# A change to a kernel

A Trainium2 kernel in Tile for eight cores. Each change is traced through the code before it is run; then its result is given, and at the end why.

## The inputs

From the reference program:

~~~python
kernel_name = 'mk_vit_tower_d2_tok_img1024_r4_cc9b58'
~~~

The reference program's inputs, by name, type and shape, before any split over the cores:

~~~text
x: bfloat16 [128, 3, 64, 64]
L0_tok_W: bfloat16 [256, 768]
L0_tok_b: bfloat16 [256]
L0_tok_pos_emb: bfloat16 [16, 256]
L0_attn_W_attn: bfloat16 [256, 768]
L0_attn_b_attn: bfloat16 [768]
L0_attn_W_proj: bfloat16 [256, 256]
L0_attn_b_proj: bfloat16 [256]
L0_ffn_gate_w: bfloat16 [8, 256]
L0_ffn_gate_b: bfloat16 [8]
L0_ffn_w0: bfloat16 [8, 512, 256]
L0_ffn_b0: bfloat16 [8, 512]
L0_ffn_w1: bfloat16 [8, 512, 256]
L0_ffn_b1: bfloat16 [8, 512]
L0_ffn_w2: bfloat16 [8, 256, 512]
L0_ffn_b2: bfloat16 [8, 256]
L1_attn_W_qkv: bfloat16 [256, 768]
L1_attn_b_qkv: bfloat16 [768]
L1_attn_W_proj: bfloat16 [256, 256]
L1_attn_b_proj: bfloat16 [256]
L1_ffn_Wr: bfloat16 [256, 9]
L1_ffn_Wg: bfloat16 [9, 256, 704]
L1_ffn_Wu: bfloat16 [9, 256, 704]
L1_ffn_Wd: bfloat16 [9, 704, 256]
~~~

## The kernel

This version passes the check below.

~~~python
import numpy as np
import ml_dtypes
from concourse import mybir
from concourse import bass
from concourse.kernels.custom_comms.mesh import tile_mesh_allgather_device
BF = mybir.dt.bfloat16
F16 = mybir.dt.float16
F32 = mybir.dt.float32
ALU = mybir.AluOpType
ACT = mybir.ActivationFunctionType
AX = mybir.AxisListType
CORES = ("core_a", "core_b", "hbm")
GROUPS = [list(range(8))]
def input_shard_spec():
    return {
        "x": (CORES, None, None, None),
        "L0_ffn_w0": (CORES, None, None),
        "L0_ffn_w1": (CORES, None, None),
        "L0_ffn_w2": (CORES, None, None),
    }
def _consts():
    bf = ml_dtypes.bfloat16
    p = np.arange(128)
    ident = np.eye(128, dtype=np.float32)
    mask = np.repeat((p[:, None] // 16 == np.arange(8)[None, :]).astype(np.float32), 16, axis=1)
    sel = np.zeros((128, 128), np.float32)
    for n in range(16):
        sel[n] = p % 16 == n
    sel[16] = 1.0
    q = p % 16
    k = np.arange(16)
    causal = np.where(k[None, :] > q[:, None], -1e30, 0.0)
    alibi = np.zeros((128, 2, 16), np.float32)
    for m in range(2):
        h = p // 16 + 8 * m
        slope = 2.0 ** -(h + 1.0)
        alibi[:, m] = np.where(k[None, :] > q[:, None], -1e30, 4.0 * slope[:, None] * (k[None, :] - q[:, None]))
    rot = np.zeros((128, 16, 128), np.float32)
    freqs = 10000.0 ** (-2.0 * np.arange(8) / 16)
    for t in range(16):
        for c in range(0, 128, 2):
            a = t * freqs[(c % 16) // 2]
            cs, sn = np.cos(a), np.sin(a)
            rot[c, t, c] = cs
            rot[c + 1, t, c] = -sn
            rot[c, t, c + 1] = sn
            rot[c + 1, t, c + 1] = cs
    packed = np.concatenate([ident, sel, alibi.reshape(128, 32), causal.astype(np.float32)], axis=1).astype(bf)
    return packed, np.concatenate([ident, mask], axis=1).astype(np.float16), rot.reshape(128, 2048).astype(np.float16)
def kernel(tc, ins, outs):
    nc = tc.nc
    out = outs[0]
    packed_np, p16_np, rot_np = _consts()
    packed_d = nc.inline_tensor(packed_np, name="packed_consts")
    p16_d = nc.inline_tensor(p16_np, name="p16_consts")
    rot_d = nc.inline_tensor(rot_np, name="rot_const")
    with tc.block(name="body", schedule_with_timeline_sim=True):
        with tc.sbuf_pool(name="w", bufs=1) as wp, tc.sbuf_pool(name="s", bufs=2) as sp, tc.psum_pool(name="ps", bufs=1) as pp:
            packed = wp.tile([128, 304], BF, name="packed")
            nc.scalar.dma_start(out=packed[:], in_=packed_d[:, :])
            xt = wp.tile([128, 3, 512], BF, name="xt", tag="qbd0")
            nc.sync.dma_start(out=xt[:], in_=ins["x"][:, :, :, :].flatten().rearrange("(j p f) -> p j f", j=3, p=128))
            wtok = wp.tile([128, 2, 768], BF, name="wtok", tag="pbd0")
            nc.scalar.dma_start(out=wtok[:], in_=ins["L0_tok_W"][:, :].rearrange("(a p) f -> p a f", p=128))
            wn_ = wp.tile([128, 3072], BF, name="wn_", tag="w8")
            w0n = wn_[:, 0:1024].rearrange("p (a d) -> p a d", a=4)
            w1n = wn_[:, 1024:2048].rearrange("p (a d) -> p a d", a=4)
            w2n = wn_[:, 2048:3072].rearrange("p (a d) -> p a d", a=2)
            nc.sync.dma_start(out=w1n, in_=ins["L0_ffn_w1"][0].rearrange("(a p) d -> p a d", p=128))
            nc.sync.dma_start(out=w0n, in_=ins["L0_ffn_w0"][0].rearrange("(a p) d -> p a d", p=128))
            nc.sync.dma_start(out=w2n, in_=ins["L0_ffn_w2"][0].rearrange("(a p) h -> p a h", p=128))
            oneh = wp.tile([8, 8, 128], F16, name="oneh")
            neghalf = wp.tile([128, 1], F32, name="neghalf")
            nc.gpsimd.memset(neghalf[:], -0.5)
            warm = wp.tile([128, 1], F32, name="warm")
            nc.scalar.activation(warm[:], neghalf[:], ACT.Exp)
            p16 = wp.tile([128, 256], F16, name="p16")
            nc.sync.dma_start(out=p16[:], in_=p16_d[:, :])
            ident = packed[:, 0:128]
            sel = packed[:, 128:256]
            alibi = packed[:, 256:288].rearrange("p (m k) -> p m k", m=2)
            causal = packed[:, 288:304]
            id16 = p16[:, 0:128]
            mask = p16[:, 128:256].rearrange("p (a b) -> p a b", a=8)
            posb = wp.tile([128, 256], BF, name="posb")
            nc.vector.memset(posb[:], 0.0)
            nc.gpsimd.dma_start(out=posb[0:16], in_=ins["L0_tok_pos_emb"][:, :])
            nc.gpsimd.dma_start(out=posb[16:17], in_=ins["L0_tok_b"][:].rearrange("(a f) -> a f", a=1))
            wqkv = [wp.tile([128, 2, 768], BF, name=f"wqkv{l}") for l in range(2)]
            wproj = [wp.tile([128, 2, 256], BF, name=f"wproj{l}") for l in range(2)]
            nc.sync.dma_start(out=wqkv[0][:], in_=ins["L0_attn_W_attn"][:, :].rearrange("(a p) f -> p a f", p=128))
            nc.sync.dma_start(out=wproj[0][:], in_=ins["L0_attn_W_proj"][:, :].rearrange("(a p) f -> p a f", p=128))
            rowsb = wp.tile([128, 2, 768], BF, name="rowsb")
            nc.vector.memset(rowsb[:], 0.0)
            ones1 = wp.tile([128, 128], BF, name="ones1")
            nc.vector.memset(ones1[:], 0.0)
            nc.vector.memset(ones1[0:1], 1.0)
            gb = wp.tile([128, 8], BF, name="gb")
            nc.vector.memset(gb[:], 0.0)
            bpr = wp.tile([1, 2, 256], BF, name="bpr")
            brows = wp.tile([66, 128], BF, name="brows")
            brv = [brows[64:66], wp.tile([2, 128], BF, name="brow1")[:]]
            gw = wp.tile([8, 256], BF, name="gw")
            b2 = wp.tile([128, 256], BF, name="b2")
            nc.gpsimd.memset(b2[:], 0.0)
            cwTs = [wp.tile([128, 128], F16, name=f"cwT{g}") for g in range(2)]
            for g in range(2):
                nc.gpsimd.memset(cwTs[g][:], 0.0)
            def small_loads(l, q):
                nm, pj = (("L0_attn_b_attn", "L0_attn_b_proj"), ("L1_attn_b_qkv", "L1_attn_b_proj"))[l]
                q.dma_start(out=rowsb[0:1, l, 0:512], in_=ins[nm][0:512].rearrange("(a f) -> a f", a=1))
                q.dma_start(out=brv[l], in_=ins[nm][512:768].rearrange("(c p) -> c p", p=128))
                q.dma_start(out=bpr[0:1, l], in_=ins[pj][:].rearrange("(a f) -> a f", a=1))
            small_loads(0, nc.gpsimd)
            nc.gpsimd.dma_start(out=brows[0:32], in_=ins["L0_ffn_b0"][:, :].rearrange("e (c p) -> (e c) p", p=128))
            nc.gpsimd.dma_start(out=brows[32:64], in_=ins["L0_ffn_b1"][:, :].rearrange("e (c p) -> (e c) p", p=128))
            nc.sync.dma_start(out=gw[:], in_=ins["L0_ffn_gate_w"][:, :])
            nc.gpsimd.dma_start(out=gb[0:1], in_=ins["L0_ffn_gate_b"][:].rearrange("(a f) -> a f", a=1))
            nc.sync.dma_start(out=b2[0:8], in_=ins["L0_ffn_b2"][:, :])
            wr = wp.tile([128, 2, 9], BF, name="wr")
            rot = wp.tile([128, 16, 128], F16, name="rot")
            wg = wp.tile([128, 2, 6336], BF, name="wg")
            wu = wp.tile([128, 2, 6336], BF, name="wu")
            wd = wp.tile([128, 50, 256], BF, name="wd")
            wz = wp.tile([128, 4, 256], BF, name="wz")
            nc.vector.memset(wz[0:64], 0.0)
            def load_l1():
                gt = wp.tile([1, 16], BF, name="gt")
                gate = nc.sync.dma_start(out=gt[:], in_=wTa[0:1, 0, 0:16])
                def ld(dst, src):
                    nc.sync.dma_start(out=dst, in_=src)
                with tc.issue_after(gate.ins):
                    ld(wqkv[1][:], ins["L1_attn_W_qkv"][:, :].rearrange("(a p) f -> p a f", p=128))
                    small_loads(1, nc.sync)
                    ld(rot[:], rot_d[:, :].rearrange("p (t f) -> p t f", t=16))
                    ld(wproj[1][:], ins["L1_attn_W_proj"][:, :].rearrange("(a p) f -> p a f", p=128))
                    ld(wr[:], ins["L1_ffn_Wr"][:, :].rearrange("(a p) e -> p a e", p=128))
                    wdf = ins["L1_ffn_Wd"][:, :, :].rearrange("e h d -> (e h) d")
                    for e in range(9):
                        o = 704 * e
                        ld(wg[:, :, o:o + 704], ins["L1_ffn_Wg"][e].rearrange("(a p) f -> p a f", p=128))
                        ld(wu[:, :, o:o + 704], ins["L1_ffn_Wu"][e].rearrange("(a p) f -> p a f", p=128))
                        if e % 2 == 0:
                            c0 = 11 * e // 2
                            n = min(11, 49 - c0)
                            ld(wd[:, c0:c0 + n], wdf[128 * c0:128 * (c0 + n)].rearrange("(a p) d -> p a d", p=128))
                            if e < 8:
                                r = 704 * (e + 1)
                                ld(wz[64:128, e // 2], wdf[r:r + 64])
                            else:
                                ld(wd[0:64, 49], wdf[6272:6336])
            def pbank(shape, dt, tag, bufs):
                return pp.tile(shape, dt, name="p_" + tag, tag=tag, bufs=bufs)
            marks = {}
            def layernorm_T(g, key, bank):
                def S_(shape, dt, name):
                    return sp.tile(shape, dt, name=name, tag=name + key, bufs=1)
                st = S_([128, 6], F32, "st")
                nc.vector.bn_stats(st[:], h[g][:])
                mv = S_([128, 2], F32, "mv")
                nc.vector.bn_aggr(mv[:], st[:])
                rs = S_([128, 1], F32, "rs")
                ve = S_([128, 1], F32, "ve")
                nc.gpsimd.tensor_scalar(ve[:], mv[:, 1:2], 1e-5, None, ALU.add)
                nc.gpsimd.tensor_tensor(rs[:], ve[:], neghalf[:], ALU.pow)
                xn = S_([128, 256], F16, "xn")
                nc.vector.tensor_scalar(xn[:], h[g][:], mv[:, 0:1], rs[:], ALU.subtract, ALU.mult)
                pt = pbank([128, 2, 128], F16, bank, 1)
                for c in range(2):
                    nc.tensor.transpose(pt[:, c], xn[:, 128 * c:128 * c + 128], id16)
                xnT = S_([128, 2, 128], F16, "xnT")
                nc.vector.tensor_copy(xnT[:], pt[:])
                return xnT
            def attention(l, g):
                def S_(shape, dt, name):
                    return sp.tile(shape, dt, name=name, tag=f"{name}a{g}", bufs=1)
                W = wqkv[l]
                xnT = layernorm_T(g, f"a{g}", f"m{g}")
                ps = pbank([128, 4, 128], F32, f"m{g}", 1)
                for j in range(4):
                    biased = l == 1 or j < 2
                    if biased:
                        nc.tensor.matmul(ps[:, j], rowsb[:, l, 128 * j:128 * j + 128], ones1[:], start=True, stop=False)
                    for c in range(2):
                        nc.tensor.matmul(ps[:, j], W[:, c, 128 * j:128 * j + 128], xnT[:, c], start=c == 0 and not biased, stop=c == 1)
                qk = S_([128, 4, 128], F16, "qk")
                nc.vector.tensor_copy(qk[:, 0:2], ps[:, 0:2])
                nc.scalar.copy(qk[:, 2:4], ps[:, 2:4])
                if l == 1:
                    ps = pbank([128, 4, 8, 16], F32, f"m{g}", 1)
                    for t in range(16):
                        nc.tensor.matmul(
                            ps[:, :, :, t], rot[:, t], qk[:].rearrange("p j (i t) -> p j i t", t=16)[:, :, :, t],
                            start=True, stop=True, skip_group_check=True,
                        )
                    qk = S_([128, 4, 128], F16, "qr")
                    nc.vector.tensor_copy(qk[:, 0:2], ps[:, 0:2].rearrange("p j i t -> p j (i t)"))
                    nc.scalar.copy(qk[:, 2:4], ps[:, 2:4].rearrange("p j i t -> p j (i t)"))
                qbd = wp.tile([128, 2, 8, 8, 16], F16, name="qbd", tag=f"qbd{g}")
                for m in range(2):
                    nc.vector.tensor_tensor(
                        qbd[:, m],
                        qk[:, m].rearrange("p (i q) -> p i q", q=16).unsqueeze(2).broadcast_to([128, 8, 8, 16]),
                        mask.unsqueeze(1).broadcast_to([128, 8, 8, 16]), ALU.mult,
                    )
                V = S_([128, 16, 17], F16, "V")
                nc.gpsimd.memset(V[:, :, 16:17], 1.0)
                pv = pbank([128, 16, 16], F32, f"m{g}", 1)
                for c in range(2):
                    nc.tensor.matmul(pv[:].rearrange("p a b -> p (a b)"), xnT[:, c], W[:, c, 512:768], start=c == 0, stop=c == 1)
                nc.scalar.copy(V[:, :, 0:16], pv[:])
                S = pbank([128, 2, 8, 16], F32, f"m{g}", 1)
                bm = alibi.unsqueeze(2).broadcast_to([128, 2, 8, 16]) if l == 0 else causal.unsqueeze(1).broadcast_to([128, 16, 16])
                nc.tensor.matmul(S[:], ident, bm, start=True, stop=False, skip_group_check=True)
                for m in range(2):
                    for i in range(8):
                        marks[f"s{l}{g}"] = nc.tensor.matmul(S[:, m, i], qbd[:, m, i].rearrange("p a b -> p (a b)"), qk[:, 2 + m, 16 * i:16 * i + 16], start=False, stop=True, skip_group_check=True).ins
                Sv = S[:].rearrange("p m i k -> p (m i) k")
                mx = S_([128, 16], F32, "mx")
                nc.vector.tensor_reduce(mx[:], Sv, AX.X, ALU.max)
                sc = S_([128, 16, 16], F32, "sc")
                nc.vector.tensor_tensor(sc[:], Sv, mx[:].unsqueeze(2).broadcast_to([128, 16, 16]), ALU.subtract)
                P = S_([128, 256], F16, "P")
                nc.scalar.activation(P[:], sc[:].rearrange("p a b -> p (a b)"), ACT.Exp, scale=0.25)
                if l == 0 and g == 1:
                    nc.scalar.activation(warm[:], P[:, 0:1], ACT.Silu)
                pt = pbank([128, 2, 128], F16, f"m{g}", 1)
                for m in range(2):
                    nc.tensor.transpose(pt[:, m], P[:, 128 * m:128 * m + 128], id16)
                PT = S_([128, 256], F16, "PT")
                nc.vector.tensor_copy(PT[:], pt[:].rearrange("p a b -> p (a b)"))
                pbd = wp.tile([128, 16, 8, 16], F16, name="pbd", tag=f"pbd{g}")
                for m in range(2):
                    nc.vector.tensor_tensor(
                        pbd[:, 8 * m:8 * m + 8],
                        PT[:, 128 * m:128 * m + 128].rearrange("p (h q) -> p h q", q=16).unsqueeze(2).broadcast_to([128, 8, 8, 16]),
                        mask.unsqueeze(1).broadcast_to([128, 8, 8, 16]), ALU.mult,
                    )
                O = pbank([128, 16, 17], F32, f"m{g}", 1)
                for hh in range(16):
                    nc.tensor.matmul(O[:, hh], pbd[:, hh].rearrange("p a b -> p (a b)"), V[:, hh], start=True, stop=True, skip_group_check=True)
                ri = S_([128, 16], F32, "ri")
                nc.vector.reciprocal(ri[:], O[:, :, 16])
                On = S_([128, 256], F16, "On")
                nc.vector.tensor_tensor(On[:].rearrange("p (a b) -> p a b", b=16), O[:, :, 0:16], ri[:].unsqueeze(2).broadcast_to([128, 16, 16]), ALU.mult)
                pt2 = pbank([128, 2, 128], F16, f"m{g}", 1)
                for c in range(2):
                    nc.tensor.transpose(pt2[:, c], On[:, 128 * c:128 * c + 128], id16)
                oT = S_([128, 2, 128], F16, "oT")
                nc.scalar.copy(oT[:], pt2[:])
                ps = pbank([128, 256], F32, f"m{g}", 1)
                nc.tensor.matmul(ps[:], ones1[:], rowsb[:, l, 512:768], start=True, stop=False)
                for c in range(2):
                    nc.tensor.matmul(ps[:], oT[:, c], wproj[l][:, c], start=False, stop=c == 1)
                nc.vector.tensor_tensor(h[g][:], h[g][:], ps[:], ALU.add)
            def router(lg_ps, E, S_):
                lg = S_([128, E], F32, "lg")
                nc.vector.tensor_copy(lg[:], lg_ps)
                m8 = S_([128, 8], F32, "m8")
                nc.vector.max(m8[:], lg[:])
                df = S_([128, 1], F32, "df")
                nc.vector.tensor_tensor(df[:], m8[:, 0:1], m8[:, 1:2], ALU.subtract)
                th = S_([128, 1], F32, "th")
                nc.scalar.activation(th[:], df[:], ACT.Tanh, scale=0.5)
                wd_ = S_([128, 1], F32, "wd_")
                nc.vector.tensor_scalar(wd_[:], th[:], -0.5, 0.5, ALU.mult, ALU.add)
                t1 = S_([128, E], F32, "t1")
                nc.vector.tensor_scalar(t1[:], lg[:], m8[:, 0:1], th[:], ALU.is_ge, ALU.mult)
                t2 = S_([128, E], F32, "t2")
                nc.vector.tensor_scalar(t2[:], lg[:], m8[:, 1:2], None, ALU.is_ge)
                cw = S_([128, E], F32, "cw")
                nc.vector.scalar_tensor_tensor(cw[:], t1[:], wd_[:], t2[:], ALU.add, ALU.mult)
                return cw
            def ffn0(g):
                def S_(shape, dt, name):
                    return sp.tile(shape, dt, name=name, tag=f"{name}f{g}", bufs=1)
                xnT = layernorm_T(g, f"f{g}", "r")
                ps = pbank([128, 8], F32, "r", 1)
                nc.tensor.matmul(ps[:], ones1[:], gb[:], start=True, stop=False)
                for c in range(2):
                    nc.tensor.matmul(ps[:], xnT[:, c], gwT[:, c], start=False, stop=c == 1)
                cw = router(ps[:], 8, S_)
                cwh = S_([128, 8], F16, "cwh")
                nc.vector.tensor_copy(cwh[:], cw[:])
                pt = pbank([8, 128], F16, "r", 1)
                nc.tensor.transpose(pt[:], cwh[:], id16)
                cwT = cwTs[g]
                nc.vector.tensor_copy(cwT[0:8], pt[:])
                cwB = wp.tile([128, 8, 128], F16, name="cwB", tag=("w8", "wtm")[g])
                for q in range(2):
                    ps = pbank([128, 4, 128], F32, "r", 1)
                    for s in range(4):
                        nc.tensor.matmul(ps[:, s], oneh[:, 4 * q + s], cwT[0:8], start=True, stop=True, skip_group_check=True)
                    nc.scalar.copy(cwB[:, 4 * q:4 * q + 4], ps[:])
                yield
                po = pbank([128, 256], F32, "o", 1)
                nc.tensor.matmul(po[:], cwT[:], b2[:], start=True, stop=False)
                for e in range(8):
                    act = wp.tile([128, 4, 128], F16, name="act", tag="act", bufs=5)
                    p0 = pbank([128, 4, 128], F32, "x", 4)
                    p1 = pbank([128, 4, 128], F32, "x", 4)
                    for j, ps in ((0, p1), (1, p0)):
                        for hc in range(4):
                            for c in range(2):
                                o = 1024 * j + 512 * c + 128 * hc
                                marks[f"f0{g}"] = nc.tensor.matmul(ps[:, hc], wTa[:, e, o:o + 128], xnT[:, c], start=c == 0, stop=c == 1).ins
                    sl = sp.tile([128, 4, 128], F16, name="sl4", bufs=3)
                    for hc in range(4):
                        nc.scalar.activation(sl[:, hc], p1[:, hc], ACT.Silu, bias=biasT[:, 32 + 4 * e + hc:33 + 4 * e + hc])
                    for hc in range(4):
                        nc.vector.scalar_tensor_tensor(act[:, hc], p0[:, hc], biasT[:, 4 * e + hc:4 * e + hc + 1], sl[:, hc], ALU.add, ALU.mult)
                    nc.gpsimd.tensor_tensor(act[:], act[:], cwB[:, e].unsqueeze(1).broadcast_to([128, 4, 128]), ALU.mult)
                    for hc in range(4):
                        nc.tensor.matmul(po[:], act[:, hc], wTb[:, e, 256 * hc:256 * hc + 256], start=False, stop=e == 7 and hc == 3)
                nc.vector.tensor_tensor(h[g][:], h[g][:], po[:], ALU.add)
            def ffn1(g):
                def S_(shape, dt, name):
                    return sp.tile(shape, dt, name=name, tag=f"{name}f{g}", bufs=1)
                xnT = layernorm_T(g, f"f{g}", "r")
                ps = pbank([128, 9], F32, "r", 1)
                for c in range(2):
                    nc.tensor.matmul(ps[:], xnT[:, c], wr[:, c], start=c == 0, stop=c == 1)
                cw = router(ps[:], 9, S_)
                yield
                po = None
                for u in range(13):
                    n = 4 if u < 12 else 2
                    act = wp.tile([128, 4, 128], F16, name="act", tag="act", bufs=5)
                    p0 = pbank([128, 4, 128], F32, "x", 4)
                    p1 = pbank([128, 4, 128], F32, "x", 4)
                    for wt, ps in ((wg, p1), (wu, p0)):
                        for s in range(n):
                            f = 4 * u + s
                            M = min(128, 6336 - 128 * f)
                            for c in range(2):
                                marks[f"f1{g}"] = nc.tensor.matmul(ps[0:M, s], wt[:, c, 128 * f:128 * f + M], xnT[:, c], start=c == 0, stop=c == 1).ins
                    sl = sp.tile([128, 4, 128], F16, name="sl4", bufs=3)
                    for a, b, M in ((0, n, 128),) if u < 12 else ((0, 1, 128), (1, 2, 64)):
                        nc.scalar.activation(sl[0:M, a:b], p1[0:M, a:b], ACT.Silu)
                        nc.vector.tensor_tensor(act[0:M, a:b], p0[0:M, a:b], sl[0:M, a:b], ALU.mult)
                    for s in range(n):
                        f = 4 * u + s
                        r = f % 11
                        e = 2 * (f // 11)
                        if r == 0:
                            po = pbank([128, 256], F32, "o", 1)
                        if r == 5:
                            nc.tensor.matmul(po[:], act[0:64, s], wd[0:64, f], start=False, stop=True)
                            nc.vector.scalar_tensor_tensor(h[g][:], po[:], cw[:, e:e + 1], h[g][:], ALU.mult, ALU.add)
                            if e < 8:
                                po = pbank([128, 256], F32, "o", 1)
                                nc.tensor.matmul(po[:], act[:, s], wz[:, e // 2], start=True, stop=False)
                        else:
                            nc.tensor.matmul(po[:], act[:, s], wd[:, f], start=r == 0, stop=r == 10)
                            if r == 10:
                                nc.vector.scalar_tensor_tensor(h[g][:], po[:], cw[:, e + 1:e + 2], h[g][:], ALU.mult, ALU.add)
            xp = wp.tile([128, 3, 4, 128], BF, name="xp", tag="qbd1")
            for j in range(3):
                nc.vector.tensor_copy(
                    xp[:, j].rearrange("p x (a b) -> p x a b", a=8),
                    xt[:, j].rearrange("p (a x b) -> p x a b", a=8, x=4),
                )
            pTs = wp.tile([128, 3, 2, 256], BF, name="pTs", tag="pbd1")
            wTs = wp.tile([128, 6, 256], BF, name="wTs")
            for nx in range(4):
                tmp = pbank([128, 3, 128], BF, "x", 4)
                for j in range(3):
                    nc.tensor.transpose(tmp[:, j], xp[:, j, nx], ident)
                tv = tmp[:].rearrange("p a b -> p (a b)").rearrange("p (i c y a) -> p c i y a", i=16, c=3, y=4)
                for c in range(3):
                    eng = nc.vector.tensor_copy if c != 1 else nc.scalar.copy
                    eng(pTs[:, c].rearrange("p a (i y x) -> p x i y a", y=4, x=4)[:, nx], tv[:, c])
            for f in range(3):
                tmp = pbank([128, 2, 2, 128], BF, "x", 4)
                for s in range(2):
                    for a in range(2):
                        nc.tensor.transpose(tmp[:, s, a], wtok[:, a, 128 * (2 * f + s):128 * (2 * f + s) + 128], ident)
                eng = nc.vector.tensor_copy if f % 2 else nc.scalar.copy
                eng(wTs[:, 2 * f:2 * f + 2].rearrange("p a b -> p (a b)"), tmp[:].rearrange("p s a b -> p (s a b)"))
            h = [wp.tile([128, 256], F32, name=f"h{g}") for g in range(2)]
            for g in range(2):
                ps = pbank([128, 256], F32, f"m{g}", 1)
                for f in range(6):
                    nc.tensor.matmul(ps[:], pTs[:, f // 2, f % 2, 128 * g:128 * g + 128], wTs[:, f], start=f == 0, stop=False)
                nc.tensor.matmul(ps[:], sel, posb[:], start=False, stop=True)
                nc.vector.tensor_copy(h[g][:], ps[:])
            wTm = wp.tile([128, 2048], BF, name="wTm", tag="wtm")
            wTn = wp.tile([128, 1024], BF, name="wTn")
            for j, wn in enumerate((w1n, w0n)):
                for c in range(2):
                    tmp = pbank([128, 4, 128], BF, "x", 4)
                    for a in range(4):
                        nc.tensor.transpose(tmp[:, a], wn[:, a, 128 * c:128 * c + 128], ident)
                    eng = nc.vector.tensor_copy if c else nc.scalar.copy
                    eng(wTm[:, 1024 * j + 512 * c:1024 * j + 512 * c + 512], tmp[:].rearrange("p a b -> p (a b)"))
            for hh in range(2):
                tmp = pbank([128, 2, 2, 128], BF, "x", 4)
                for s in range(2):
                    for a in range(2):
                        k = 2 * hh + s
                        nc.tensor.transpose(tmp[:, s, a], w2n[:, a, 128 * k:128 * k + 128], ident)
                eng = nc.vector.tensor_copy if hh else nc.scalar.copy
                eng(wTn[:, 512 * hh:512 * hh + 512], tmp[:].rearrange("p s a b -> p (s a b)"))
            wTa = wp.tile([128, 8, 2048], BF, name="wTa")
            wTb = wp.tile([128, 8, 1024], BF, name="wTb")
            with tc.collective(replica_groups=GROUPS, shared_outs=[wTa[:], wTb[:]], sems=2) as cc:
                ia = cc.remote_dma_broadcast_einops(wTa[:], wTm[:], remote_sem=cc.sems[0], repeat="R p f -> S p R f")
                ib = cc.remote_dma_broadcast_einops(wTb[:], wTn[:], remote_sem=cc.sems[1], repeat="R p f -> S p R f")
                cc.wait_inc(cc.sems[0], ia, acquire=[wTa[:]])
                cc.wait_inc(cc.sems[1], ib, acquire=[wTb[:]])
            load_l1()
            biasT = wp.tile([128, 66], F32, name="biasT")
            bvT = wp.tile([128, 4], BF, name="bvT")
            tb = pbank([128, 66], BF, "r", 1)
            tc.keep_in_program_order(nc.tensor.transpose(tb[:], brows[:], ident[0:66, 0:66]))
            nc.vector.tensor_copy(biasT[:], tb[:])
            nc.vector.tensor_copy(bvT[:, 0:2], tb[:, 64:66])
            gwT = wp.tile([128, 2, 8], BF, name="gwT")
            tg = pbank([128, 2, 8], BF, "r", 1)
            for c in range(2):
                nc.tensor.transpose(tg[:, c], gw[:, 128 * c:128 * c + 128], ident[0:8, 0:8])
            nc.vector.tensor_copy(gwT[:], tg[:])
            def out_bias(l):
                if l:
                    tv = pbank([128, 2], BF, "r", 1)
                    nc.tensor.transpose(tv[:], brv[1], ident[0:2, 0:2])
                    nc.vector.tensor_copy(bvT[:, 2:4], tv[:])
                ps = pbank([1, 256], F32, "r", 1)
                for c in range(2):
                    nc.tensor.matmul(ps[:], bvT[:, 2 * l + c:2 * l + c + 1], wproj[l][:, c], start=c == 0, stop=c == 1)
                nc.vector.tensor_tensor(rowsb[0:1, l, 512:768], ps[:], bpr[0:1, l], ALU.add)
            f0 = [ffn0(g) for g in range(2)]
            f1 = [ffn1(g) for g in range(2)]
            out_bias(0)
            attention(0, 0)
            nc.vector.tensor_copy(oneh[:], id16[0:8, 0:8].unsqueeze(2).broadcast_to([8, 8, 128]))
            next(f0[0])
            with tc.issue_after(marks["s00"]):
                attention(0, 1)
            next(f0[1])
            next(f0[0], None)
            out_bias(1)
            attention(1, 0)
            next(f1[0])
            with tc.issue_after(marks["f00"]):
                next(f0[1], None)
            attention(1, 1)
            next(f1[1])
            of = out[:, :, :].rearrange("(r g i) n d -> g (i n) r d", r=8, g=2)
            def emit(g):
                hb = wp.tile([128, 256], BF, name=f"hb{g}")
                nc.vector.tensor_copy(hb[:], h[g][:])
                allh = wp.tile([128, 8, 256], BF, name=f"allh{g}", tag=f"qbd{g}")
                tile_mesh_allgather_device(tc, allh[:], hb[:], "R p f -> S p R f", replica_groups=GROUPS)
                nc.sync.dma_start(out=of[g], in_=allh[:])
            next(f1[0], None)
            emit(0)
            with tc.issue_after(marks["f10"]):
                next(f1[1], None)
            emit(1)
~~~

## The check

Each version is built for the chip and then run in the instruction-level simulator with its race detector on. The run must end, and the outputs must be finite and agree with the reference within bounds. A version can fail by a data race, a semaphore race, a deadlock, NaN or inf, wrong values, a read of memory that it has not written, or a refusal by the build. The simulator fills memory that was never written with NaN and refuses most reads of bytes that still belong to an earlier tile. Tile gives a tile its slot at its first write; tiles of one tag take their slots in the order in which the code first writes them, while other ready work may be reordered; a deadlock over slots is found when the kernel is built.

## Change 1, to the kernel above

~~~diff
--- before.py
+++ after.py
@@ -11,6 +11,7 @@
 AX = mybir.AxisListType
 CORES = ("core_a", "core_b", "hbm")
 GROUPS = [list(range(8))]
+SLOTS = 64
 def input_shard_spec():
     return {
         "x": (CORES, None, None, None),
@@ -46,7 +47,9 @@
             rot[c, t, c + 1] = sn
             rot[c + 1, t, c + 1] = cs
     packed = np.concatenate([ident, sel, alibi.reshape(128, 32), causal.astype(np.float32)], axis=1).astype(bf)
-    return packed, np.concatenate([ident, mask], axis=1).astype(np.float16), rot.reshape(128, 2048).astype(np.float16)
+    tri = (p[:, None] < p[None, :]).astype(np.float32)
+    slots = np.tile(np.arange(SLOTS) - 1000.0, (128, 1))
+    return packed, np.concatenate([ident, mask, tri, slots], axis=1).astype(np.float16), rot.reshape(128, 2048).astype(np.float16)
 def kernel(tc, ins, outs):
     nc = tc.nc
     out = outs[0]
@@ -69,12 +72,11 @@
             nc.sync.dma_start(out=w1n, in_=ins["L0_ffn_w1"][0].rearrange("(a p) d -> p a d", p=128))
             nc.sync.dma_start(out=w0n, in_=ins["L0_ffn_w0"][0].rearrange("(a p) d -> p a d", p=128))
             nc.sync.dma_start(out=w2n, in_=ins["L0_ffn_w2"][0].rearrange("(a p) h -> p a h", p=128))
-            oneh = wp.tile([8, 8, 128], F16, name="oneh")
             neghalf = wp.tile([128, 1], F32, name="neghalf")
             nc.gpsimd.memset(neghalf[:], -0.5)
             warm = wp.tile([128, 1], F32, name="warm")
             nc.scalar.activation(warm[:], neghalf[:], ACT.Exp)
-            p16 = wp.tile([128, 256], F16, name="p16")
+            p16 = wp.tile([128, 384 + SLOTS], F16, name="p16")
             nc.sync.dma_start(out=p16[:], in_=p16_d[:, :])
             ident = packed[:, 0:128]
             sel = packed[:, 128:256]
@@ -82,6 +84,8 @@
             causal = packed[:, 288:304]
             id16 = p16[:, 0:128]
             mask = p16[:, 128:256].rearrange("p (a b) -> p a b", a=8)
+            tri = p16[:, 256:384]
+            slots = p16[:, 384:384 + SLOTS]
             posb = wp.tile([128, 256], BF, name="posb")
             nc.vector.memset(posb[:], 0.0)
             nc.gpsimd.dma_start(out=posb[0:16], in_=ins["L0_tok_pos_emb"][:, :])
@@ -92,6 +96,8 @@
             nc.sync.dma_start(out=wproj[0][:], in_=ins["L0_attn_W_proj"][:, :].rearrange("(a p) f -> p a f", p=128))
             rowsb = wp.tile([128, 2, 768], BF, name="rowsb")
             nc.vector.memset(rowsb[:], 0.0)
+            ones16 = wp.tile([128, 128], F16, name="ones16")
+            nc.vector.memset(ones16[:], 1.0)
             ones1 = wp.tile([128, 128], BF, name="ones1")
             nc.vector.memset(ones1[:], 0.0)
             nc.vector.memset(ones1[0:1], 1.0)
@@ -119,11 +125,11 @@
             nc.sync.dma_start(out=b2[0:8], in_=ins["L0_ffn_b2"][:, :])
             wr = wp.tile([128, 2, 9], BF, name="wr")
             rot = wp.tile([128, 16, 128], F16, name="rot")
-            wg = wp.tile([128, 2, 6336], BF, name="wg")
-            wu = wp.tile([128, 2, 6336], BF, name="wu")
-            wd = wp.tile([128, 50, 256], BF, name="wd")
-            wz = wp.tile([128, 4, 256], BF, name="wz")
-            nc.vector.memset(wz[0:64], 0.0)
+            wg = wp.tile([128, 2, 6400], BF, name="wg")
+            wu = wp.tile([128, 2, 6400], BF, name="wu")
+            wd = wp.tile([128, 9, 6, 256], BF, name="wd")
+            nc.gpsimd.memset(wg[:, :, 6336:6400], 0.0)
+            nc.gpsimd.memset(wu[:, :, 6336:6400], 0.0)
             def load_l1():
                 gt = wp.tile([1, 16], BF, name="gt")
                 gate = nc.sync.dma_start(out=gt[:], in_=wTa[0:1, 0, 0:16])
@@ -135,20 +141,12 @@
                     ld(rot[:], rot_d[:, :].rearrange("p (t f) -> p t f", t=16))
                     ld(wproj[1][:], ins["L1_attn_W_proj"][:, :].rearrange("(a p) f -> p a f", p=128))
                     ld(wr[:], ins["L1_ffn_Wr"][:, :].rearrange("(a p) e -> p a e", p=128))
-                    wdf = ins["L1_ffn_Wd"][:, :, :].rearrange("e h d -> (e h) d")
                     for e in range(9):
                         o = 704 * e
                         ld(wg[:, :, o:o + 704], ins["L1_ffn_Wg"][e].rearrange("(a p) f -> p a f", p=128))
                         ld(wu[:, :, o:o + 704], ins["L1_ffn_Wu"][e].rearrange("(a p) f -> p a f", p=128))
-                        if e % 2 == 0:
-                            c0 = 11 * e // 2
-                            n = min(11, 49 - c0)
-                            ld(wd[:, c0:c0 + n], wdf[128 * c0:128 * (c0 + n)].rearrange("(a p) d -> p a d", p=128))
-                            if e < 8:
-                                r = 704 * (e + 1)
-                                ld(wz[64:128, e // 2], wdf[r:r + 64])
-                            else:
-                                ld(wd[0:64, 49], wdf[6272:6336])
+                        ld(wd[:, e, 0:5], ins["L1_ffn_Wd"][e, 0:640].rearrange("(a p) d -> p a d", p=128))
+                        ld(wd[0:64, e, 5], ins["L1_ffn_Wd"][e, 640:704])
             def pbank(shape, dt, tag, bufs):
                 return pp.tile(shape, dt, name="p_" + tag, tag=tag, bufs=bufs)
             marks = {}
@@ -170,12 +168,12 @@
                     nc.tensor.transpose(pt[:, c], xn[:, 128 * c:128 * c + 128], id16)
                 xnT = S_([128, 2, 128], F16, "xnT")
                 nc.vector.tensor_copy(xnT[:], pt[:])
-                return xnT
+                return xn, xnT
             def attention(l, g):
                 def S_(shape, dt, name):
                     return sp.tile(shape, dt, name=name, tag=f"{name}a{g}", bufs=1)
                 W = wqkv[l]
-                xnT = layernorm_T(g, f"a{g}", f"m{g}")
+                _, xnT = layernorm_T(g, f"a{g}", f"m{g}")
                 ps = pbank([128, 4, 128], F32, f"m{g}", 1)
                 for j in range(4):
                     biased = l == 1 or j < 2
@@ -274,7 +272,7 @@
             def ffn0(g):
                 def S_(shape, dt, name):
                     return sp.tile(shape, dt, name=name, tag=f"{name}f{g}", bufs=1)
-                xnT = layernorm_T(g, f"f{g}", "r")
+                _, xnT = layernorm_T(g, f"f{g}", "r")
                 ps = pbank([128, 8], F32, "r", 1)
                 nc.tensor.matmul(ps[:], ones1[:], gb[:], start=True, stop=False)
                 for c in range(2):
@@ -313,47 +311,124 @@
                     for hc in range(4):
                         nc.tensor.matmul(po[:], act[:, hc], wTb[:, e, 256 * hc:256 * hc + 256], start=False, stop=e == 7 and hc == 3)
                 nc.vector.tensor_tensor(h[g][:], h[g][:], po[:], ALU.add)
+            route = {}
             def ffn1(g):
                 def S_(shape, dt, name):
                     return sp.tile(shape, dt, name=name, tag=f"{name}f{g}", bufs=1)
-                xnT = layernorm_T(g, f"f{g}", "r")
+                xn, xnT = layernorm_T(g, f"f{g}", "r")
                 ps = pbank([128, 9], F32, "r", 1)
                 for c in range(2):
                     nc.tensor.matmul(ps[:], xnT[:, c], wr[:, c], start=c == 0, stop=c == 1)
-                cw = router(ps[:], 9, S_)
+                lg = S_([128, 9], F32, "lg")
+                nc.vector.tensor_copy(lg[:], ps[:])
+                m8 = S_([128, 8], F32, "m8")
+                nc.vector.max(m8[:], lg[:])
+                chosen = S_([128, 9], F16, "chosen")
+                nc.vector.tensor_scalar(chosen[:], lg[:], m8[:, 1:2], None, ALU.is_ge)
+                pos = pbank([128, 9], F32, "r", 1)
+                nc.tensor.matmul(pos[:], tri, chosen[:], start=True, stop=True)
+                place = S_([128, 9], F16, "place")
+                nc.vector.scalar_tensor_tensor(place[:], chosen[:], -1000.0, pos[:], ALU.mult, ALU.add)
+                onehot = wp.tile([128, 2048], F16, name="onehot", tag=f"pbd{g}")
+                pick = onehot[:, 0:9 * SLOTS].rearrange("p (e s) -> p e s", e=9)
+                gf = onehot[:, 9 * SLOTS:18 * SLOTS]
+                give = gf.rearrange("p (e s) -> p e s", e=9)
+                giveT = onehot[:, 18 * SLOTS:18 * SLOTS + 640].rearrange("p (k t) -> p k t", k=5)
+                nc.vector.tensor_tensor(
+                    pick, slots.unsqueeze(1).broadcast_to([128, 9, SLOTS]),
+                    place[:].unsqueeze(2).broadcast_to([128, 9, SLOTS]), ALU.is_equal,
+                )
+                xg = wp.tile([128, 9, 2, SLOTS], F16, name="xg", tag=f"qbd{g}")
+                for k, (a, b) in enumerate(((0, 1), (1, 5), (5, 9))):
+                    n = (b - a) * SLOTS
+                    ps = pbank([128, 2, n], F32, "x", 4)
+                    for c in range(2):
+                        nc.tensor.matmul(ps[:, c], xn[:, 128 * c:128 * c + 128], pick[:, a:b].rearrange("p e s -> p (e s)"), start=True, stop=True, skip_group_check=True)
+                    for c in range(2):
+                        eng = nc.scalar.copy if c else nc.vector.tensor_copy
+                        eng(xg[:, a:b, c], ps[:, c].rearrange("p (e s) -> p e s", e=b - a))
+                df = S_([128, 1], F32, "df")
+                nc.vector.tensor_tensor(df[:], m8[:, 0:1], m8[:, 1:2], ALU.subtract)
+                th = S_([128, 1], F32, "th")
+                nc.scalar.activation(th[:], df[:], ACT.Tanh, scale=0.5)
+                wd_ = S_([128, 1], F32, "wd_")
+                nc.vector.tensor_scalar(wd_[:], th[:], -0.5, 0.5, ALU.mult, ALU.add)
+                t1 = S_([128, 9], F32, "t1")
+                nc.vector.tensor_scalar(t1[:], lg[:], m8[:, 0:1], th[:], ALU.is_ge, ALU.mult)
+                cw = S_([128, 9], F32, "cw")
+                nc.vector.scalar_tensor_tensor(cw[:], t1[:], wd_[:], chosen[:], ALU.add, ALU.mult)
+                nc.gpsimd.tensor_tensor(give, pick, cw[:].unsqueeze(2).broadcast_to([128, 9, SLOTS]), ALU.mult)
+                pt = pbank([128, 5, 128], F16, "r", 1)
+                for k in range(5):
+                    w = min(128, 9 * SLOTS - 128 * k)
+                    nc.tensor.transpose(pt[0:w, k], gf[:, 128 * k:128 * k + w], id16)
+                nc.scalar.copy(giveT[:, 0:4], pt[:, 0:4])
+                nc.scalar.copy(giveT[0:64, 4], pt[0:64, 4])
+                cnt = pbank([128, 9], F32, "r", 1)
+                nc.tensor.matmul(cnt[:], ones16, chosen[:], start=True, stop=True)
+                full = S_([128, 1], F32, "full")
+                nc.vector.tensor_reduce(full[:], cnt[:], AX.X, ALU.max)
+                route[g] = (xnT, cw, place, full)
                 yield
                 po = None
-                for u in range(13):
-                    n = 4 if u < 12 else 2
-                    act = wp.tile([128, 4, 128], F16, name="act", tag="act", bufs=5)
-                    p0 = pbank([128, 4, 128], F32, "x", 4)
-                    p1 = pbank([128, 4, 128], F32, "x", 4)
+                out_ps = pbank([128, 256], F32, f"m{g}", 1)
+                for e in range(9):
+                    p0 = pbank([128, 6, SLOTS], F32, "x", 4)
+                    p1 = pbank([128, 6, SLOTS], F32, "x", 4)
                     for wt, ps in ((wg, p1), (wu, p0)):
-                        for s in range(n):
-                            f = 4 * u + s
-                            M = min(128, 6336 - 128 * f)
+                        for k in range(6):
+                            o = 704 * e + 128 * k
                             for c in range(2):
-                                marks[f"f1{g}"] = nc.tensor.matmul(ps[0:M, s], wt[:, c, 128 * f:128 * f + M], xnT[:, c], start=c == 0, stop=c == 1).ins
-                    sl = sp.tile([128, 4, 128], F16, name="sl4", bufs=3)
-                    for a, b, M in ((0, n, 128),) if u < 12 else ((0, 1, 128), (1, 2, 64)):
-                        nc.scalar.activation(sl[0:M, a:b], p1[0:M, a:b], ACT.Silu)
-                        nc.vector.tensor_tensor(act[0:M, a:b], p0[0:M, a:b], sl[0:M, a:b], ALU.mult)
-                    for s in range(n):
-                        f = 4 * u + s
-                        r = f % 11
-                        e = 2 * (f // 11)
-                        if r == 0:
-                            po = pbank([128, 256], F32, "o", 1)
-                        if r == 5:
-                            nc.tensor.matmul(po[:], act[0:64, s], wd[0:64, f], start=False, stop=True)
-                            nc.vector.scalar_tensor_tensor(h[g][:], po[:], cw[:, e:e + 1], h[g][:], ALU.mult, ALU.add)
-                            if e < 8:
-                                po = pbank([128, 256], F32, "o", 1)
-                                nc.tensor.matmul(po[:], act[:, s], wz[:, e // 2], start=True, stop=False)
-                        else:
-                            nc.tensor.matmul(po[:], act[:, s], wd[:, f], start=r == 0, stop=r == 10)
-                            if r == 10:
-                                nc.vector.scalar_tensor_tensor(h[g][:], po[:], cw[:, e + 1:e + 2], h[g][:], ALU.mult, ALU.add)
+                                marks[f"f1{g}"] = nc.tensor.matmul(ps[:, k], wt[:, c, o:o + 128], xg[:, e, c], start=c == 0, stop=c == 1).ins
+                    act = wp.tile([128, 6, SLOTS], F16, name="act1", tag="act", bufs=5)
+                    sl = sp.tile([128, 6, SLOTS], F16, name="sl6", tag="sl4", bufs=3)
+                    nc.scalar.activation(sl[:], p1[:], ACT.Silu)
+                    nc.vector.tensor_tensor(act[:], p0[:], sl[:], ALU.mult)
+                    s = e % 2
+                    if s == 0:
+                        po = pbank([128, 2, 2, SLOTS], F32, "o", 1)
+                    for c in range(2):
+                        for k in range(6):
+                            K = 64 if k == 5 else 128
+                            nc.tensor.matmul(po[:, c, s], wd[0:K, e, k, 128 * c:128 * c + 128], act[0:K, k], start=k == 0, stop=k == 5)
+                    if s == 1 or e == 8:
+                        W = 64 * (s + 1)
+                        yT = sp.tile([128, 2, 2 * SLOTS], F16, name="yT", bufs=2)
+                        nc.vector.tensor_copy(yT[:, :, 0:W], po[:, :, 0:s + 1].rearrange("p c s w -> p c (s w)"))
+                        pt = pbank([128, 2, 128], F16, "o", 1)
+                        for c in range(2):
+                            nc.tensor.transpose(pt[0:W, c], yT[:, c, 0:W], id16)
+                        y = sp.tile([128, 256], F16, name="y", bufs=2)
+                        nc.scalar.copy(y[0:W], pt[0:W].rearrange("p a b -> p (a b)"))
+                        nc.tensor.matmul(out_ps[:], giveT[0:W, e // 2], y[0:W], start=e == 1, stop=e == 8)
+                    if e == 3:
+                        yield
+                nc.vector.tensor_tensor(h[g][:], h[g][:], out_ps[:], ALU.add)
+            def dense1(g):
+                xnT, cw, place, _ = route[g]
+                t = sp.tile([128, 9], F32, name="lt")
+                nc.vector.tensor_scalar(t[:], place[:], SLOTS - 1000.0, None, ALU.is_ge)
+                left = sp.tile([128, 9], F32, name="left")
+                nc.vector.scalar_tensor_tensor(left[:], place[:], -500.0, t[:], ALU.is_lt, ALU.mult)
+                nc.vector.tensor_tensor(left[:], left[:], cw[:], ALU.mult)
+                for e in range(9):
+                    po = pbank([128, 256], F32, "o", 1)
+                    for a, b in ((0, 4), (4, 6)):
+                        p0 = pbank([128, 4, 128], F32, "x", 4)
+                        p1 = pbank([128, 4, 128], F32, "x", 4)
+                        for wt, ps in ((wg, p1), (wu, p0)):
+                            for k in range(a, b):
+                                o = 704 * e + 128 * k
+                                for c in range(2):
+                                    nc.tensor.matmul(ps[:, k - a], wt[:, c, o:o + 128], xnT[:, c], start=c == 0, stop=c == 1)
+                        act = wp.tile([128, 4, 128], F16, name="act2", tag="act", bufs=5)
+                        sl = sp.tile([128, 4, 128], F16, name="sl2", tag="sl4", bufs=3)
+                        nc.scalar.activation(sl[:, 0:b - a], p1[:, 0:b - a], ACT.Silu)
+                        nc.vector.tensor_tensor(act[:, 0:b - a], p0[:, 0:b - a], sl[:, 0:b - a], ALU.mult)
+                        for k in range(a, b):
+                            K = 64 if k == 5 else 128
+                            nc.tensor.matmul(po[:], act[0:K, k - a], wd[0:K, e, k], start=k == 0, stop=k == 5)
+                    nc.vector.scalar_tensor_tensor(h[g][:], po[:], left[:, e:e + 1], h[g][:], ALU.mult, ALU.add)
             xp = wp.tile([128, 3, 4, 128], BF, name="xp", tag="qbd1")
             for j in range(3):
                 nc.vector.tensor_copy(
@@ -361,7 +436,7 @@
                     xt[:, j].rearrange("p (a x b) -> p x a b", a=8, x=4),
                 )
             pTs = wp.tile([128, 3, 2, 256], BF, name="pTs", tag="pbd1")
-            wTs = wp.tile([128, 6, 256], BF, name="wTs")
+            wTs = wp.tile([128, 6, 256], BF, name="wTs", tag="wTs")
             for nx in range(4):
                 tmp = pbank([128, 3, 128], BF, "x", 4)
                 for j in range(3):
@@ -433,6 +508,7 @@
             f1 = [ffn1(g) for g in range(2)]
             out_bias(0)
             attention(0, 0)
+            oneh = wp.tile([8, 8, 128], F16, name="oneh", tag="wTs")
             nc.vector.tensor_copy(oneh[:], id16[0:8, 0:8].unsqueeze(2).broadcast_to([8, 8, 128]))
             next(f0[0])
             with tc.issue_after(marks["s00"]):
@@ -453,8 +529,19 @@
                 allh = wp.tile([128, 8, 256], BF, name=f"allh{g}", tag=f"qbd{g}")
                 tile_mesh_allgather_device(tc, allh[:], hb[:], "R p f -> S p R f", replica_groups=GROUPS)
                 nc.sync.dma_start(out=of[g], in_=allh[:])
-            next(f1[0], None)
+            for _ in f1[0]:
+                pass
+            with tc.issue_after(marks["f10"]):
+                next(f1[1])
+            over = wp.tile([1, 1], mybir.dt.int32, name="over")
+            most = wp.tile([1, 1], F32, name="most")
+            nc.vector.tensor_tensor(most[:], route[0][3][0:1], route[1][3][0:1], ALU.max)
+            nc.vector.tensor_scalar(over[:], most[:], SLOTS + 0.5, None, ALU.is_ge)
+            ov = nc.values_load(over[0:1, 0:1], min_val=0, max_val=1)
+            with tc.If(ov > 0):
+                for g in range(2):
+                    dense1(g)
             emit(0)
-            with tc.issue_after(marks["f10"]):
-                next(f1[1], None)
+            for _ in f1[1]:
+                pass
             emit(1)
~~~

### Trace

1. Hunks, in order.
- `SLOTS = 64`. `_consts` adds `tri` (128 columns) and `slots` (64), and `p16` grows from 256 to 448 columns.
- `oneh` moves to tag `wTs`. `ones16` is a new F16 tile.
- `wg` and `wu` widen to 6400 columns with a zeroed tail. `wd` becomes [128, 9, 6, 256], `wz` goes, and the loads are per expert.
- `layernorm_T` returns `xn, xnT`.
- `ffn1` is rewritten as a gather, nine experts on 64 slots, and a scatter. It uses tags `pbd{g}`, `qbd{g}`, `x`, `r`, `o`, `m{g}`, `act`, `sl4`, and new `yT`, `y`.
- `dense1` covers overflow under `tc.If`, and the tail is reordered.

2. Constants. `concatenate([ident, mask, tri, slots])` gives 128+128+128+64 = 448 = `384 + SLOTS`. The slot values run from -1000 to -937, which are exact integers in fp16. The `p16` DMA writes them all before use.

3. `oneh` on `wTs`. It needs 8·128·2 = 2048 B and the slot has 6·256·2 = 3072. `wTs` is last read by the patch matmuls that make `h`. `oneh` is written after `attention(0, 0)` in code and read in `ffn0`. `ffn0` reads the Python name only when `next(f0[0])` runs, by which time it is bound.

4. Weight extents. Does k = 5 of e = 8 leave `wg`? The offset is 704·8 + 640 = 6272, and +128 = 6400, the new width. Columns 6336 to 6399 come from the two gpsimd memsets. For e = 0, k = 5 takes columns 640 to 767, so its upper half belongs to expert 1, but the down matmul uses `act[0:K, k]` with K = 64. `wd[64:128, e, 5]` is never written, and both users slice `wd[0:K, e, k]` with K = 64 there. No NaN enters by this road.

5. Ranking. `matmul(pos, tri, chosen)` gives pos[m] = sum over k < m of chosen[k], since `tri` is 1 where p < column. For a chosen token `place` is -1000 + rank, otherwise 0 to 127. `is_equal` against -1000 to -937 picks ranks 0 to 63 only. The values are exact in fp16.

6. `onehot` layout. `pick` takes 0:576, `gf` 576:1152 and `giveT` 1152:1792, inside 2048. For k = 4, w = 576-512 = 64. The copies write `giveT[:, 0:4]` and `giveT[0:64, 4]`. The readers take `giveT[0:W, e // 2]` at e = 1, 3, 5, 7 with W = 128 (indices 0 to 3) and at e = 8 with W = 64 (index 4). Every byte read has been written.

7. Gather. `ps` is [128, 2, n] with n = 64, 256, 256, so at most 2048 B, one bank. The lhsT `xn` is [tokens, features], so the result is features by slots. `xg[:, a:b, c]` has e-by-64 shape, like the rearranged `ps[:, c]`. `xg` is 2304 B in a 4096 B slot. `xn` of tag `xnf{g}` has no later writer.

8. Experts in PSUM. `p0` and `p1` are 6·64·4 = 1536 B. `po` is 1024 B with four groups, each finished before the next starts. By the Trainium skill's PSUM page a start clears bits over the bank, not data, so finished groups keep their sums. `out_ps` sits alone in bank `m{g}`: start at e = 1, additions at 3, 5 and 7, stop at 8. Banks are m0, m1, r, o and four x, eight in all.

9. The `o` chain, bufs = 1. At e = 1 `yT` copies `po`, then `pt` takes the slot, `y` copies it, and e = 2 opens a new `po`. At e = 8, s = 0 and W = 64, and only `po[:, :, 0:1]` is read. Unused slots give zero columns and zero `giveT` rows. No cycle appears.

10. Tag order on `x`. f1[1]'s gathers precede f1[0]'s experts in code, and they depend on `attention(1, 1)` and f0[1], neither of which needs f1[0]'s experts. The consequence is a wait, not a deadlock.

11. Space. Tags in `wp` sum to about 189,292 B. `sp` holds layernorm 4256, attention 11,584, router items about 480, `sl4` 3072, `yT` and `y` 2048, `lt` and `left` 144: 21,584. The total is 210,876 B. Rounding small tiles to 32 B adds about 1170, giving 212,046 against about 212,800. It fits by about 800 B, with nothing known of what the all-gather helper takes.

12. Overflow path. `t` marks place ≥ -936, that is rank ≥ 64, and `is_lt -500` excludes unchosen tokens. `left` weights those by `cw`. The h[1] addition commutes with the open `out_ps`, which uses `m1` while `dense1` uses `o` and `x`. At the second yield, after e = 3, `po` and `pt` are finished. `over` and `most` are written before `values_load`.

13. Generators. f1[0] was advanced once, and the `for` exhausts it. f1[1] goes to e = 3 under `issue_after`, then finishes. `marks["f10"]` exists by then.

14. Operand forms of the new instructions. `nc.tensor.matmul(pos[:], tri, chosen[:], ...)` passes `tri`, a slice of `p16` and so an access pattern. `nc.tensor.matmul(cnt[:], ones16, chosen[:], start=True, stop=True)` passes `ones16`. Is that a slice too? Its binding is `ones16 = wp.tile([128, 128], F16, name="ones16")`, a tile object, and the memset beside it writes `ones16[:]`. Bare names elsewhere, such as `id16`, `ident`, `sel`, `mask` and `causal`, are all bound to slices, and `ones1` is always given with an index. So this is the only place where an instruction gets a tile without an index. Whether the matmul builder converts a tile is not printed, and the Trainium skill does not say. If it does not, the line stops the build on every schedule, before anything runs.

15. Remaining operands. The gpsimd multiply `give` reads and writes SBUF only, as the skill's ban on PSUM for that engine requires. `scalar_tensor_tensor` on `pos` has one PSUM tensor, and the `act` product has `p0` in PSUM and `sl` in SBUF.

16. Weighing. Routing arithmetic, slots, banks and extents hold. What stays open is the unindexed `ones16`, and after it the thin space margin and the conditional block. A refusal at `ones16` would be met first and on every schedule. The forecast is a build refusal, held with moderate confidence; if a bare tile is accepted, a pass is expected.

Verdict before the run: the build refuses it (chance of passing: 45 in 100).

### Result

The version passed the check.

## Why change 1 passed

A near version deadlocked:

~~~text
concourse.bass_interp.DeadlockException: Deadlock detected!
Tile p_o_2165 (needed by I-2159, BassTileConditionalBlock from kernel.py::541) is waiting for a slot of tag 'o' of pool 'ps' (bufs=1); all of that tag's slots are held by p_o_2128.
If the tiles on a line above must be live at the same time, raise bufs= for their tag or give some of them another tag.
Core 0, ins I-2963, InstTensorCopy from kernel.py::528 deadlocked waiting for instruction I-2560, InstTensorScalarPtr from kernel.py::431 to complete in instruction I-2963
[cut]
~~~

From that version to this one:

~~~diff
--- before.py
+++ after.py
@@ -402,5 +402,5 @@
                         nc.scalar.copy(y[0:W], pt[0:W].rearrange("p a b -> p (a b)"))
                         nc.tensor.matmul(out_ps[:], giveT[0:W, e // 2], y[0:W], start=e == 1, stop=e == 8)
-                    if e == 2:
+                    if e == 3:
                         yield
                 nc.vector.tensor_tensor(h[g][:], h[g][:], out_ps[:], ALU.add)
~~~

The easiest place to break is the `tc.If` block. `dense1` needs tag `o`, which has one slot, while `ffn1(1)` is suspended at its second `yield`.

The line that keeps this right is `if e == 3:`. At e = 3, s = 1, so `yT` has copied `po`, the following `pt` has been copied to `y`, and no `o` tile is still owed a read.

The near version yields at e = 2. There s = 0, and the `po` just opened still waits for expert 3's matmuls and the `yT` copy, which the code places after the block. They need `x` tiles first written after `dense1`'s, so they cannot go ahead of it. The block needs `o`, and the holder needs what follows the block.

The message says this: `p_o_2165`, needed by the conditional block, waits for the slot held by `p_o_2128`, likely that open `po`. The stuck copy is likely `emit(0)`'s `hb`, waiting for `dense1`'s update of `h[0]`.

The rules are that an `If` is scheduled as one unit, and that tiles of one tag are first written in code order. They come from Tile's behaviour and the message, not from a chip rule. The build stops, so nothing reaches a chip.

The trace in hindsight. Step 14 only raised an open point, and what it says is true. Step 16 went wrong by forecasting a refusal from it. It took `nc.tensor.matmul(cnt[:], ones16, chosen[:], start=True, stop=True)` as the leading risk only because no other line passes a bare tile and no rule was known. This build accepted the form. The printed code does not show acceptance beforehand, but it shows no refusal either, so the point deserved a small weight.

Step 12 did reach the right place: "At the second yield, after e = 3, `po` and `pt` are finished". It closed it in one clause and never asked what an open `po` would do to the `tc.If` block. Trying e = 2 by hand, where s = 0, would have shown that this line carries the risk.

Step 11's `wp` sum is 8 bytes low: the tiles that the code gives `wp` add to 189,300. The build shows that the space fits.

To carry over. When a generator is suspended around a `tc.If` block, list the tiles still open at that yield, and check that the block needs no slot whose holder is released only by code after the block.
